# A change to a kernel

A Trainium2 kernel in raw Bass. Each change is traced through the code before it is run; then its result is given, and at the end why.

## The inputs

The reference program's inputs, by name, type and shape:

~~~text
x: float32 [2, 192, 64, 64]
L0_conv_w_qkv: float32 [576, 192]
L0_conv_b_qkv: float32 [576]
L0_conv_w_dw: float32 [576, 1, 3, 3]
L0_conv_b_dw: float32 [576]
L0_conv_w_proj: float32 [192, 192]
L0_conv_b_proj: float32 [192]
L0_conv_temperature: float32 [4, 1, 1]
L1_conv_ln_w: float32 [192]
L1_conv_ln_b: float32 [192]
L1_conv_Wq: float32 [192, 192]
L1_conv_Wk: float32 [192, 192]
L1_conv_Wv: float32 [192, 192]
L1_conv_w1: float32 [1]
L1_conv_w2: float32 [1]
~~~

## The kernel

This version passes the check below. Parts that the changes do not touch are left out, as marked.

~~~python
from contextlib import ExitStack
import concourse.bass as bass
from concourse import mybir
F32 = mybir.dt.float32
F16 = mybir.dt.float16
F32R = mybir.dt.float32r
ALU = mybir.AluOpType
ACT = mybir.ActivationFunctionType
AX_X = mybir.AxisListType.X
B, C, HH, WW = 2, 192, 64, 64
N = HH * WW
HEADS, HD = 4, 48
CT, CP = 2, 96
P = 128
HALF = 64
KR = HALF + HD
CH = 512
NCH = N // CH
KT = N // P
NB = 1024
# ... lines 21 to 31 left out
PR = 4
# ... lines 33 to 40 left out
def group_norm_and_store(nc, x, consts, z_dram):
    with ExitStack() as ctx:
        def sb(name, shape, dt=F32):
            return ctx.enter_context(nc.sbuf_tensor(name, shape, dt))
        def sem(name):
            return ctx.enter_context(nc.semaphore(name))
# ... lines 47 to 67 left out
        with nc.Block() as block:
# ... lines 69 to 91 left out
            def _(dve):
# ... lines 93 to 106 left out
                link(dve.tensor_tensor(dev[:, :], mean[:, :], ps[0:CP, 0, 0:NT], ALU.subtract))
                link(dve.tensor_copy(mean[:, :], ps[0:CP, 0, 0:NT]))
                link(dve.tensor_tensor(dev[:, :], dev[:, :], dev[:, :], ALU.mult))
                dve.tensor_tensor(var[:, :], mv[:, :, 1], dev[:, :], ALU.add).then_inc(asked, 1)
                dve.wait_ge(summed, 2)
                dve.wait_ge(asked, 2)
                dve.tensor_scalar(var[:, :], ps[0:CP, 1, 0:NT], 1e-5, None, ALU.add).then_inc(pow_asked, 1)
                dve.wait_ge(powed, 2)
                dve.wait_ge(pow_asked, 1)
                link(dve.scalar_tensor_tensor(out=t[:, :], in0=var[:, :], scalar=-0.5, in1=y[:, :], op0=ALU.mult, op1=ALU.mult))
                link(dve.tensor_tensor(t[:, :], t[:, :], y[:, :], ALU.mult))
                link(dve.scalar_tensor_tensor(out=y[:, :], in0=t[:, :], scalar=1.5, in1=y[:, :], op0=ALU.add, op1=ALU.mult))
# ... lines 119 to 124 stand in the diff
    def next(self):
        self.n += 1
        return self.base + self.n - 1, (self.n - 1) % 2
def layer0(nc, z_dram, w_qkv, vecs, temperature, consts, ss_dram, rn_dram, o_dram):
    with ExitStack() as ctx:
        def sb(name, shape, dt=F32):
            return ctx.enter_context(nc.sbuf_tensor(name, shape, dt))
        def psum(name, shape):
            return ctx.enter_context(nc.psum_tensor(name, shape, F32))
        def sem(name):
            return ctx.enter_context(nc.semaphore(name))
# ... lines 136 to 156 left out
        prob = sb("prob", [P, PR, NB])
# ... lines 158 to 160 left out
        ident = sb("ident", [P, P])
# ... lines 162 to 170 left out
        ps_s = psum("ps_s", [P, 2, NB])
# ... lines 172 to 205 left out
        with nc.Block() as block:
            @block.sync
            def _(sp):
                sp.dma_start(ident[:, :], consts["ident"]).then_inc(const_in, 16)
# ... lines 210 to 224 left out
                def store_block(g, j):
# ... lines 226 to 230 left out
                    sp.sem_inc(o_stored, 1)
# ... lines 232 to 246 left out
                def split_out(slot, k, scores_needed):
                    if scores_needed is not None:
                        sp.wait_ge(scores, scores_needed)
                    for c in range(4):
                        cols = slice(c * NB, (c + 1) * NB)
                        half = slice(c * CH, (c + 1) * CH)
                        sp.wait_ge(unit_op, 8 * k + 2 * c + 2)
                        for dst, src in ((q_a[0:HD], hi[0:HD]), (q_a[HD:2 * HD], hi[0:HD]), (k_a[0:HD], hi[HALF:KR]),
                                         (k_a[2 * HD:P], hi[HALF:HALF + REST])):
                            sp.dma_start(dst[:, slot, cols], src[:, c % 2, :]).then_inc(split_in[c % 2], 16)
# ... lines 257 to 314 left out
            def _(pool):
# ... lines 316 to 323 left out
                def prepare(k, convs):
                    pool.wait_ge(conv_op, CONV_OPS * convs)
                    for c in range(4):
                        cols = slice(c * NB, (c + 1) * NB)
# ... lines 328 to 361 left out
            def _(pe):
# ... lines 363 to 406 left out
                def score(slot, g, a):
# ... lines 408 to 410 left out
                    for n in (a, a + 1):
                        j, m = n // KT, n % KT
                        pe.wait_ge(exped, STEPS * g + n + 1)
                        for h in range(2):
                            cols = slice(j * NB + h * CH, j * NB + (h + 1) * CH)
# ... lines 416 to 487 left out
            def _(dve):
# ... lines 489 to 535 left out
                def split(k, chunks=range(4)):
                    dve.wait_ge(rn_in, 32 * k + 32)
                    for c in chunks:
                        cols = slice(c * NB, (c + 1) * NB)
# ... lines 540 to 566 left out
                def finish(g, j, use):
                    n, bank = use
                    full(n)
                    dve.reciprocal(rden[:, :], ps_h[:, bank, :]).then_inc(help_free, 1)
                    dve.wait_ge(help_free, n + 1)
                    dve.wait_ge(o_stored, NBL * g + j + 1)
                    dve.tensor_tensor(o_s[:, j % 2, :], acc_s[:, :], rden[:, :], ALU.mult).then_inc(o_op, 1)
                dve.sem_inc(acc_free, 2)
                dve.sem_inc(o_op, 1)
                dve.wait_ge(const_in, 16 * NCONST)
                dve.tensor_scalar(tabs[:, :], temp[:, :], -1.0, None, ALU.mult).then_inc(vstep, 1)
# ... lines 578 to 581 left out
                dve.tensor_scalar(tabs[:, :], tabs[:, :], -1.0, SAFE, ALU.mult, ALU.add).then_inc(vstep, 1)
# ... lines 583 to 589 left out
                dve.reciprocal(root[:, :], root[:, :]).then_inc(vstep, 1)
                dve.wait_ge(vstep, 6)
                dve.scalar_tensor_tensor(out=alpha[:, :, 0], in0=temp[:, :], scalar=SPLIT / ROOT, in1=root[:, :],
                                         op0=ALU.mult, op1=ALU.mult).then_inc(vstep, 1)
# ... lines 594 to 690 left out
def layer1(nc, x, o_dram, weights, consts, m_dram, r_dram, res_dram, q_dram, out):
    with ExitStack() as ctx:
        def sb(name, shape, dt=F32, scope=None):
            return (scope or ctx).enter_context(nc.sbuf_tensor(name, shape, dt))
        def psum(name, shape):
            return ctx.enter_context(nc.psum_tensor(name, shape, F32))
        def sem(name):
            return ctx.enter_context(nc.semaphore(name))
        QB = 1024
        NQ = N // QB
# ... lines 701 to 711 stand in the diff
        prob = [gp[:, s, :] for s in range(2)]
# ... lines 713 to 719 stand in the diff
        wv = sb("wv", [CP, CT, C])
        wp = sb("wp", [CP, CT, C])
        pvec = sb("pvec", [CP, CT, 3])
        mixw = sb("mixw", [P, 2])
        mix = sb("mix", [P, 8])
        mtmp = sb("mtmp", [P, 2])
        group = sb("group1", [CP, CP])
        meanm = sb("meanm", [CP, CP])
        ident = sb("ident1", [P, P])
# ... lines 729 to 731 left out
        mhalf = sb("mhalf1", [P, KT])
        tv = sb("tv", [P, KT])
        ty = sb("ty", [P, KT])
        tt = sb("tt", [P, KT])
        nmx = sb("nmx", [P, NQ])
        nbias = sb("nbias", [P, 2, NQ])
        nbmin = sb("nbmin", [P, 2])
        sums = sb("sums", [P, 2, NQ])
        fac = sb("fac", [P, 2, NQ])
# ... lines 741 to 746 stand in the diff
            xg = sb("xg", [CP, CT, N], F32, first)
            o_buf = sb("o_buf", [CP, 4, CT, CH], F32, first)
            x_buf = sb("x_buf", [CP, 4, CT, CH], F32, first)
            sq_buf = sb("sq_buf", [CP, 2, CT, CH], F32, first)
        kst = sb("kst", [P, RT, N], F32R)
# ... lines 752 to 765 stand in the diff
        s_free = sem("s_free")
        stat = sem("stat")
        f_full = sem("f_full")
        wqk_set = sem("wqk_set")
# ... lines 770 to 792 left out
        mx_op = sem("mx_op")
        fac_made = sem("fac_made")
        relued = sem("relued")
        exped = sem("exped1")
        squared = sem("squared")
        c_op = sem("c_op")
# ... lines 799 to 820 stand in the diff
                for dst, src in ((wp, weights["wp"]), (wq, weights["wq"]), (wk, weights["wk"]), (wv, weights["wv"])):
                    sp.dma_start(dst[:, :, :], src).then_inc(const_in, 16)
                sp.dma_start(pvec[:, :, :], weights["pvec"]).then_inc(const_in, 16)
                sp.dma_start(mixw[:, :], weights["mix"].partition_broadcast(P)).then_inc(const_in, 16)
# ... lines 825 to 834 stand in the diff
                            sp.wait_ge(stat, (STAT + NCH) * b + c - 3)
                        cols = slice(c * CH, (c + 1) * CH)
                        for buf, src in ((o_buf, o_dram[b]), (x_buf, x[b])):
                            sp.dma_start(buf[:, s, :, :],
                                         src[:, cols].rearrange("(t p) n -> p t n", p=CP)).then_inc(chunk_in[s], 16)
                    for c in range(NCH):
                        sp.wait_ge(xg_made, NCH * b + c + 1)
                        cols = slice(c * CH, (c + 1) * CH)
                        sp.dma_start(res_dram[b, :, cols].rearrange("(t p) n -> p t n", p=CP), xg[:, :, cols]).then_inc(res_out, 16)
                    sp.wait_ge(s_free, b * PRO + 2 + 24)
# ... lines 845 to 852 left out
                    def place_k(c):
                        cols = slice(c * CH, (c + 1) * CH)
                        s = c % 2
                        sp.wait_ge(xh_made, NCH * b + c + 1)
                        for tile, to, part, t, frm, n in ((0, 0, 0, 0, 0, 96), (0, 96, 0, 1, 0, 32), (1, 0, 0, 1, 32, 64),
# ... lines 858 to 860 left out
                            sp.dma_start(kst[to:to + n, tile, cols].bitcast(F32), xs[frm:frm + n, s, part, t, :].bitcast(F32)).then_inc(k_in[s], 16)
                    def store_q(c):
                        cols = slice(c * CH, (c + 1) * CH)
                        s = c % 2
                        sp.wait_ge(ql_made, NCH * b + c + 1)
                        for part in range(2):
                            for copy in range(2):
                                r0 = (2 * part + copy) * C
                                sp.dma_start(q_dram[r0:r0 + C, cols].rearrange("(t p) n -> p t n", p=CP),
# ... lines 870 to 874 left out
                    store_q(NCH - 1)
                    for s in range(2):
                        sp.wait_ge(q_out[s], 4 * 16 * NCH // 2 * (b + 1))
                    def load_q(row, s):
# ... lines 879 to 912 stand in the diff
            def _(pool):
                pool.memset(mhalf[:, :], -0.5).then_inc(powed, 1)
                pool.wait_ge(powed, 1)
                pool.wait_ge(pow_asked, 1)
                pool.tensor_tensor(mix[:, 6:7], mix[:, 5:6], mhalf[:, 0:1], ALU.pow).then_inc(powed, 1)
                for b in range(B):
# ... lines 919 to 921 left out
                    for c in range(NCH):
                        cols = slice(c * CH, (c + 1) * CH)
                        pool.tensor_tensor(xg[:, :, cols], xg[:, :, cols], g[:, :, cols], ALU.add).then_inc(xg_made, 1)
                    pool.wait_ge(pow_asked, 2 * b + 3)
                    pool.tensor_tensor(ty[:, :], tv[:, :], mhalf[:, :], ALU.pow).then_inc(powed, 1)
                    for c in range(NCH):
# ... lines 928 to 933 stand in the diff
                act.activation(mix[:, 0:2], mixw[:, :], ACT.Exp).then_inc(mix_exp, 1)
                for b in range(B):
                    for c in range(NCH):
                        act.wait_ge(dev_made, NCH * b + c + 1)
                        if c >= 2:
                            act.wait_ge(s_full, b * USE + 16 + c - 1)
                        act.activation(sq_buf[:, c % 2, :, :], g[:, :, c * CH:(c + 1) * CH], ACT.Square).then_inc(sq_made, 1)
                    def high_x(c):
# ... lines 942 to 944 left out
                        act.activation(xs[:, c % 2, 0, :, :], g[:, :, c * CH:(c + 1) * CH], ACT.Copy).then_inc(xh_made, 1)
                    def high_qv(c):
# ... lines 947 to 950 left out
                        act.activation(qst[:, c % 2, 0, :, :], ps_s[0:CP, u % 2, :].rearrange("p (t n) -> p t n", t=CT),
                                       ACT.Copy).then_inc(ph_made, 1)
                        u += 1
                        act.wait_ge(s_full, b * USE + u + 1)
                        act.activation(v_hl[:, 4 * c:4 * c + 4, 0:C], ps_s[:, u % 2, :].rearrange("p (m d) -> p m d", m=4)[:, :, 0:C],
                                       ACT.Copy).then_inc(ph_made, 1)
# ... lines 957 to 959 left out
                            high_qv(c - 1)
                    high_qv(NCH - 1)
                    def relu(row, s, c, first=False):
                        cols = slice(c * QB, (c + 1) * QB)
# ... lines 964 to 978 stand in the diff
                    def factors(row, s):
# ... lines 980 to 1041 stand in the diff
                        n[0] += 1
                        pe.wait_ge(s_free, b * PRO + n[0])
                        return (n[0] - 1) % 2
                    if b:
                        pe.wait_ge(exped, NQ * RB * b)
# ... lines 1047 to 1056 left out
                    for j, src in enumerate((0, 2)):
                        pe.wait_ge(stat, (STAT + NCH) * b + NCH + (2 if j == 0 else 6))
                        pe.matmul(ps_o[0:CP, j * 8:j * 8 + CT], group[:, :], gst[:, src, :], start=True, stop=True).then_inc(f_full, 1)
# ... lines 1060 to 1087 left out
                    def score_half(row, s, j, u, first=False):
# ... lines 1089 to 1091 left out
                        if h == 0:
                            if first and c < 2:
                                pe.wait_ge(s_free, b * PRO + 2 + PRO)
                            else:
                                pe.wait_ge(exped, NQ * (RB * b + row) + c - 1)
                        cols = slice(u * CH, (u + 1) * CH)
                        terms = [(0, 0), (3, 0), (1, 1), (4, 1), (2, 2)]
                        for t, (qt, ktile) in enumerate(terms):
                            ins = pe.matmul(ps_s[:, c % 2, h * CH:(h + 1) * CH], qs[:, s, qt, :], kst[:, ktile, cols],
# ... lines 1101 to 1160 stand in the diff
                    ins.then_inc(mix_op, 1)
                    dve.wait_ge(mix_op, m[0])
                dve.wait_ge(mix_exp, 1)
                mix_step(dve.tensor_tensor(mix[:, 2:3], mix[:, 0:1], mix[:, 1:2], ALU.add))
                mix_step(dve.reciprocal(mix[:, 3:4], mix[:, 2:3]))
                mix_step(dve.tensor_scalar(mix[:, 4:6], mix[:, 0:2], mix[:, 3:4], None, ALU.mult))
                dve.tensor_scalar(mix[:, 5:6], mix[:, 5:6], 1e-30, None, ALU.max).then_inc(pow_asked, 1)
                dve.wait_ge(pow_asked, 1)
                dve.wait_ge(powed, 2)
                mix_step(dve.scalar_tensor_tensor(out=mtmp[:, 0:1], in0=mix[:, 5:6], scalar=-0.5, in1=mix[:, 6:7], op0=ALU.mult, op1=ALU.mult))
                mix_step(dve.tensor_tensor(mtmp[:, 1:2], mtmp[:, 0:1], mix[:, 6:7], ALU.mult))
# ... lines 1172 to 1174 left out
                dve.tensor_scalar(wqk[:, :, :], ps_o[0:CP, 0:CT * C].rearrange("p (t c) -> p t c", t=CT), mix[0:CP, 7:8], None,
                                  ALU.mult).then_inc(wqk_set, 1)
                for b in range(B):
# ... lines 1178 to 1187 left out
                    for c in range(NCH):
                        s = c % 4
                        cols = slice(c * CH, (c + 1) * CH)
# ... lines 1191 to 1195 left out
                        ins.then_inc(s_free, 1)
                        dve.wait_ge(s_free, b * PRO + 2 + n[0])
# ... lines 1198 to 1210 left out
                    dve.tensor_scalar(gst[:, 2, :], ps_o[0:CP, 8:8 + CT], 1e-5, None, ALU.add).then_inc(pow_asked, 1)
# ... lines 1212 to 1216 left out
                    dve.scalar_tensor_tensor(out=gst[:, 3, :], in0=gst[:, 4, :], scalar=1.5, in1=gst[:, 3, :],
                                             op0=ALU.add, op1=ALU.mult).then_inc(g_ready, 1)
                    dve.wait_ge(g_ready, b + 1)
                    for t in range(CT):
                        dve.tensor_scalar(g[:, t, :], xg[:, t, :], gst[:, 0, t:t + 1], gst[:, 3, t:t + 1],
                                          ALU.subtract, ALU.mult).then_inc(g_made, 1)
                    dve.wait_ge(g_made, CT * b + CT)
                    for c in range(NCH):
                        cols = slice(c * CH, (c + 1) * CH)
# ... lines 1226 to 1231 left out
                        dve.sem_inc(s_free, 1)
                    for c in range(NCH):
                        i = full()
                        dve.tensor_copy(vb[0:CP, c * CH:(c + 1) * CH], ps_s[0:CP, i, 0:CH]).then_inc(s_free, 1)
# ... lines 1236 to 1238 left out
                    dve.tensor_scalar(tv[:, :], tv[:, :], 1e-5, None, ALU.add).then_inc(pow_asked, 1)
                    dve.wait_ge(pow_asked, 2 * b + 3)
                    dve.wait_ge(powed, 2 * b + 4)
                    dve.scalar_tensor_tensor(out=tt[:, :], in0=tv[:, :], scalar=-0.5, in1=ty[:, :],
                                             op0=ALU.mult, op1=ALU.mult).then_inc(tok, 1)
                    dve.wait_ge(tok, TOK * b + 1)
                    dve.tensor_tensor(tt[:, :], tt[:, :], ty[:, :], ALU.mult).then_inc(tok, 1)
                    dve.wait_ge(tok, TOK * b + 2)
                    dve.scalar_tensor_tensor(out=ty[:, :], in0=tt[:, :], scalar=1.5, in1=ty[:, :],
                                             op0=ALU.add, op1=ALU.mult).then_inc(tok, 2)
                    dve.wait_ge(r_in, 16 * b + 16)
                    def low_qv(c):
                        i = full()
                        dve.wait_ge(ph_made, 2 * (NCH * b + c) + 1)
                        dve.tensor_tensor(qst[:, c % 2, 1, :, :], ps_s[0:CP, i, :].rearrange("p (t n) -> p t n", t=CT),
                                          qst[:, c % 2, 0, :, :].bitcast(F32), ALU.subtract).then_inc(ql_made, 1)
                        dve.wait_ge(ql_made, NCH * b + c + 1)
                        dve.sem_inc(s_free, 1)
# ... lines 1257 to 1263 stand in the diff
                            dve.scalar_tensor_tensor(out=g[:, t, cols], in0=g[:, t, cols], scalar=pvec[:, t, 1:2],
                                                     in1=rn[0:CP, cols], op0=ALU.mult, op1=ALU.mult).then_inc(ln_op, 1)
                        for t in range(CT):
                            dve.wait_ge(ln_op, LN * b + 4 * c + 1 + t)
                            dve.tensor_scalar(g[:, t, cols], g[:, t, cols], pvec[:, t, 2:3], None, ALU.add).then_inc(ln_op, 1)
# ... lines 1269 to 1271 left out
                    def maximum(row, s, c):
                        at = MX * (RB * b + row)
                        dve.wait_ge(s_full, b * USE + PRO + NQ * row + c + 1)
                        dve.tensor_reduce(nmx[:, c:c + 1], ps_s[:, c % 2, :], AX_X, ALU.max, negate=True).then_inc(mx_op, 1)
                        dve.wait_ge(mx_op, at + 2 * c + 1)
                        dve.tensor_scalar(nbias[:, s, c:c + 1], nmx[:, c:c + 1], mix[:, 6:7], None, ALU.mult).then_inc(mx_op, 1)
# ... lines 1278 to 1283 stand in the diff
                        dve.tensor_tensor(part[:, :], fac[:, s, :], sums[:, s, :], ALU.mult).then_inc(c_op, 1)
# ... lines 1285 to 1360 stand in the diff
    z_dram = nc.dram_tensor("z_scratch", [B, C, N], F32, kind="Internal").ap()
    ss_dram = nc.dram_tensor("ss_scratch", [2, N], F32, kind="Internal").ap()
    rn_dram = nc.dram_tensor("rn_scratch", [2, N], F32, kind="Internal").ap()
    o_dram = nc.dram_tensor("o_scratch", [B * HEADS, HD, N], F32, kind="Internal").ap()
    m_dram = nc.dram_tensor("m_scratch", [1, N], F32, kind="Internal").ap()
    r_dram = nc.dram_tensor("r_scratch", [1, N], F32, kind="Internal").ap()
    res_dram = nc.dram_tensor("res_scratch", [B, C, N], F32, kind="Internal").ap()
    q_dram = nc.dram_tensor("q_scratch", [4 * C, N], F32, kind="Internal").ap()
# ... lines 1369 to 1422 left out
~~~

## The check

Each version is built for the chip and then run in the instruction-level simulator with its race detector on. The run must end, and the outputs must be finite and agree with the reference within bounds. A version can fail by a data race, a semaphore race, a deadlock, NaN or inf, wrong values, a read of memory that it has not written, or a refusal by the build. The simulator fills memory that was never written with NaN and refuses most reads of bytes that still belong to an earlier tile.

## Change 1, to the kernel above

~~~diff
--- before.py
+++ after.py
@@ -119,6 +119,10 @@
                 for i in range(NT):
                     dve.tensor_scalar(xin[:, i, :], xin[:, i, :], mean[:, i:i + 1], y[:, i:i + 1],
                                       ALU.subtract, ALU.mult).then_inc(z_made, 1)
+GAIN = 64.0
+FARTHEST = 14.0
+SPAN = 8192.0
+REACH = 5
 class Uses:
     def __init__(self, base):
         self.base, self.n = base, 0
@@ -701,11 +705,10 @@
         RB = KT
         GR = 4
         NG = KT // GR
-        TR = 3
-        TU = NG + 1
         PRO = 8 * 3 + 16
         USE = PRO + RB * NQ
-        MX, CO = 2 * NQ + 1, 4
+        MX, CO = 2 * NQ + 4, 5
+        KC = KT // NQ
         RT = 2 * C // P
         gp = sb("gp", [P, CT, N])
         g = gp[0:CP, :, :]
@@ -713,7 +716,7 @@
         vb = sb("vb", [P, N])
         rn = sb("rn", [P, N])
         sqr = [vb, rn]
-        v_hl = sb("v_hl", [P, KT, 2 * C], F32R)
+        v_hl = sb("v_hl", [P, KT, 2 * C], F16)
         wq = sb("wq", [CP, CT, C])
         wk = sb("wk", [CP, CT, C])
         wqk = sb("wqk", [CP, CT, C])
@@ -741,6 +744,12 @@
         part = sb("part", [P, NQ])
         total = sb("total", [P, 1])
         coef = sb("coef", [P, 2, NQ])
+        m1 = sb("m1", [P, 2])
+        inv = sb("inv", [P, 2])
+        back = sb("back", [P, 2])
+        reach = sb("reach", [CP, CT, 4])
+        scale_v = sb("scale_v", [CP, C])
+        unscale = sb("unscale", [CP, CT])
         ob = sb("ob", [P, C])
         ob_lo = sb("ob_lo", [P, C])
         with ExitStack() as first:
@@ -752,14 +761,16 @@
         with ExitStack() as second:
             xs = sb("xs", [CP, 2, 2, CT, CH], F32R, second)
             qst = sb("qst", [CP, 2, 2, CT, CH], F32R, second)
-        at_hi = sb("at_hi", [P, 4, GR * P], F32R)
-        at_lo = sb("at_lo", [P, 4, GR * P], F32R)
+        at_hi = sb("at_hi", [P, 2, KT, P], F16)
+        at_lo = sb("at_lo", [P, 2, KT, P], F16)
+        p_hi = sb("p_hi", [P, N], F16)
+        p_lo = sb("p_lo", [P, N], F16)
         qs = sb("qs", [P, 2, 2 * RT, P], F32R)
         res = sb("res", [CP, 2, CT, P])
         ot = sb("ot", [CP, 2, CT, P])
         ps_s = psum("ps_s1", [P, 2, QB])
-        ps_t = psum("ps_t1", [P, TR, CH])
-        ps_o = psum("ps_o1", [P, CH])
+        ps_t = psum("ps_t1", [P, 2, CH])
+        ps_o = psum("ps_o1", [P, 2 * CH])
         const_in = sem("const_in1")
         chunk_in = [sem(f"chunk_in{i}") for i in range(4)]
         s_full = sem("s_full")
@@ -799,22 +810,19 @@
         p_made = sem("p_made")
         t_full = sem("t_full")
         hi_made = sem("hi_made")
-        t_free = sem("t_free")
+        lo_made = sem("lo_made1")
+        turned = [sem(f"turned{i}") for i in range(NQ)]
+        reach_op = sem("reach_op")
+        reach_full = sem("reach_full")
         w_done = sem("w_done")
         ob_lo_made = sem("ob_lo_made")
         ob_made = sem("ob_made")
         res_in = [sem(f"res_in{i}") for i in range(2)]
-        ot_out = sem("ot_out")
-        ot_stored = sem("ot_stored")
+        ot_made = sem("ot_made")
+        ot_out = [sem(f"ot_out{i}") for i in range(2)]
         NCONST = 9
         STAT, TOK, LN = 8, 4, 4 * NCH
         FUSE = 2
-        def place(q, j):
-            return j if q >= 1 and j < 2 else j + 1
-        def turn(b, row, at):
-            return TU * (RB * b + row) - 1 + at
-        def turn_bank(at):
-            return (at + TR - 1) % TR
         with nc.Block() as block:
             @block.sync
             def _(sp):
@@ -825,10 +833,9 @@
                 sp.dma_start(group[:, :], consts["group"]).then_inc(const_in, 16)
                 sp.dma_start(meanm[:, :], consts["mean"]).then_inc(const_in, 16)
                 sp.dma_start(ident[:, :], consts["ident"]).then_inc(const_in, 16)
-                sp.sem_inc(ot_stored, 2)
                 def image(b):
                     if b:
-                        sp.wait_ge(w_done, 4 + NG * RB * b)
+                        sp.wait_ge(w_done, NG * RB * b)
                     for c in range(NCH):
                         s = c % 4
                         if c >= 4:
@@ -879,34 +886,47 @@
                         sp.wait_ge(s_full, b * USE + PRO + NQ * (row - 1))
                         sp.dma_start(qs[:, s, :, :].bitcast(F32), q_dram[:, bass.ds(row * P, P)].rearrange("(t p) n -> p t n", p=P)
                                      ).then_inc(qs_in[s], 16)
-                    def load_res(row, s):
-                        sp.wait_ge(ot_stored, RB * b + row + 1)
+                    def load_res(row, s, first=False):
+                        if not first:
+                            sp.wait_ge(ot_made, RB * b + row - 1)
                         sp.dma_start(res[:, s, :, :], res_dram[b, :, bass.ds(row * P, P)].rearrange("(t p) n -> p t n", p=CP)
                                      ).then_inc(res_in[s], 16)
-                    def store(row, s, at=2):
-                        sp.wait_ge(t_free, TR + turn(b, row + 1, at) + 1)
+                    def store(row, s):
+                        sp.wait_ge(ot_made, RB * b + row + 1)
                         sp.dma_start(out[b, :, bass.ds(row * P, P)].rearrange("(t p) n -> p t n", p=CP),
-                                     ot[:, s, :, :]).then_inc(ot_out, 16)
-                        sp.wait_ge(ot_out, 16 * (RB * b + row) + 16)
-                        sp.sem_inc(ot_stored, 1)
+                                     ot[:, s, :, :]).then_inc(ot_out[s], 16)
+                    def turn_chunk(row, s, c, first=False):
+                        cols = slice(c * QB, (c + 1) * QB)
+                        if not first:
+                            sp.wait_ge(w_done, NG * (RB * b + row - 2) + 2 * c + 2)
+                        sp.wait_ge(hi_made, NQ * (RB * b + row) + c + 1)
+                        sp.dma_start_transpose(at_hi[:, s, c * KC:(c + 1) * KC, :], p_hi[:, cols]).then_inc(turned[c], 16)
+                        sp.wait_ge(lo_made, NQ * (RB * b + row) + c + 1)
+                        sp.dma_start_transpose(at_lo[:, s, c * KC:(c + 1) * KC, :], p_lo[:, cols]).then_inc(turned[c], 16)
+                    def slot(t, s, first=False, more_q=True):
+                        for c in range(NQ):
+                            turn_chunk(t, s, c, first and t < 2 and b == 0)
+                            if c == 0:
+                                if more_q:
+                                    load_q(t + 2, s)
+                                if not first:
+                                    store(t - 2, s)
+                                load_res(t, s, first and b == 0)
                     for s in range(2):
                         sp.wait_ge(k_in[s], 6 * 16 * NCH // 2 * (b + 1))
                     load_q(0, 0)
                     load_q(1, 1)
-                    load_q(2, 0)
-                    load_res(0, 0)
+                    slot(0, 0, True)
+                    slot(1, 1, True)
                     with sp.Fori(0, RB // 2 - 2) as r:
-                        for s in range(2):
-                            row = 2 * r + s
-                            load_q(row + 3, 1 - s)
-                            load_res(row + 1, 1 - s)
-                            store(row, s)
-                    for row in range(RB - 4, RB):
-                        if row + 3 < RB:
-                            load_q(row + 3, (row + 3) % 2)
-                        if row + 1 < RB:
-                            load_res(row + 1, (row + 1) % 2)
-                        store(row, row % 2, 2 if row + 1 < RB else 0)
+                        slot(2 * r + 2, 0)
+                        slot(2 * r + 3, 1)
+                    slot(RB - 2, 0, more_q=False)
+                    slot(RB - 1, 1, more_q=False)
+                    for row in (RB - 2, RB - 1):
+                        store(row, row % 2)
+                    for s in range(2):
+                        sp.wait_ge(ot_out[s], 16 * RB // 2 * (b + 1))
                 for b in range(B):
                     image(b)
             @block.gpsimd
@@ -928,6 +948,14 @@
                         pool.wait_ge(xh_made, NCH * b + c + 1)
                         pool.tensor_tensor(xs[:, c % 2, 1, :, :], g[:, :, c * CH:(c + 1) * CH],
                                            xs[:, c % 2, 0, :, :].bitcast(F32), ALU.subtract).then_inc(xl_made, 1)
+                    def lows(row, s):
+                        for c in range(NQ):
+                            cols = slice(c * QB, (c + 1) * QB)
+                            pool.wait_ge(hi_made, NQ * (RB * b + row) + c + 1)
+                            pool.tensor_tensor(p_lo[:, cols], prob[s][:, cols], p_hi[:, cols], ALU.subtract).then_inc(lo_made, 1)
+                    with pool.Fori(0, RB // 2) as r:
+                        lows(2 * r, 0)
+                        lows(2 * r + 1, 1)
             @block.scalar
             def _(act):
                 act.wait_ge(const_in, 16 * NCONST)
@@ -964,15 +992,15 @@
                         act.wait_ge(mx_op, MX * (RB * b + row) + 2 * c + 1)
                         if not first:
                             act.wait_ge(p_made, NQ * (RB * b + row - 2) + c + 1)
-                        act.activation(sqr[s][:, cols], ps_s[:, c % 2, :], ACT.Relu).then_inc(relued, 1)
+                        act.activation(sqr[s][:, cols], ps_s[:, c % 2, :], ACT.Relu, scale=GAIN).then_inc(relued, 1)
                     def square(row, s, c):
                         cols = slice(c * QB, (c + 1) * QB)
                         act.wait_ge(relued, NQ * (RB * b + row) + c + 1)
-                        act.activation(sqr[s][:, cols], sqr[s][:, cols], ACT.Square).then_inc(squared, 1)
-                    def exp_piece(row, s, c, at=None):
+                        act.activation(sqr[s][:, cols], sqr[s][:, cols], ACT.Square, scale=inv[:, s:s + 1]).then_inc(squared, 1)
+                    def exp_piece(row, s, c, first=False):
                         act.wait_ge(mx_op, MX * (RB * b + row) + 2 * c + 2)
-                        if at is not None:
-                            act.wait_ge(t_full, turn(b, row - 2, at) + 1)
+                        if not first:
+                            act.wait_ge(lo_made, NQ * (RB * b + row - 2) + c + 1)
                         act.activation(prob[s][:, c * QB:(c + 1) * QB], ps_s[:, c % 2, :], ACT.Exp,
                                        bias=nbias[:, s, c:c + 1], scale=mix[:, 6:7],
                                        accum_out=sums[:, s, c:c + 1]).then_inc(exped, 1)
@@ -980,62 +1008,50 @@
                         act.wait_ge(mx_op, MX * (RB * b + row) + MX)
                         act.activation(fac[:, s, :], nbias[:, s, :], ACT.Exp,
                                        bias=nbmin[:, s:s + 1], scale=-1.0).then_inc(fac_made, 1)
-                    def high_group(row, j, at):
-                        act.wait_ge(t_full, turn(b, row, at) + 1)
-                        act.wait_ge(w_done, NG * (RB * b + row) + j + 1)
-                        act.activation(at_hi[:, j % 4, :], ps_t[:, turn_bank(at), :], ACT.Copy).then_inc(hi_made, 1)
-                    def slot(t, s, q, new, old, last):
-                        def high(j):
-                            if q >= 0:
-                                high_group(t - 1, j, place(q, j))
-                        def fresh(row, c, sb_):
-                            exp_piece(row, sb_, c, place(q, 2 * c + 1) if q >= 0 else None)
-                        high(0)
-                        if old:
-                            exp_piece(t, s, NQ - 1, place(q - 1, 2 * NQ - 1) if q >= 1 else None)
-                            factors(t, s)
-                        high(1)
-                        high(2)
-                        if old:
-                            square(t, s, NQ - 1)
-                        for c in range(NQ):
-                            if c == 1:
-                                high(5)
-                            if c == 2:
-                                high(6)
-                                high(7)
-                            if new:
-                                relu(t + 1, 1 - s, c, q < 0)
-                            if c == 0:
-                                high(3)
-                            if new and c < NQ - 1:
-                                fresh(t + 1, c, 1 - s)
-                            if c == 0:
-                                high(4)
-                            if new and c < NQ - 1:
-                                square(t + 1, 1 - s, c)
+                    def slot(t, s, new=True, first=False, older=False):
+                        exp_piece(t, s, NQ - 1, older)
+                        factors(t, s)
+                        square(t, s, 0)
+                        square(t, s, 1)
+                        if new:
+                            relu(t + 1, 1 - s, 0, first)
+                        square(t, s, 2)
+                        if new:
+                            exp_piece(t + 1, 1 - s, 0, first)
+                        square(t, s, 3)
+                        if new:
+                            for c in range(1, NQ):
+                                relu(t + 1, 1 - s, c, first)
+                                if c < NQ - 1:
+                                    exp_piece(t + 1, 1 - s, c, first)
+                    fresh = b == 0
                     for c in range(NQ):
-                        relu(0, 0, c, True)
+                        relu(0, 0, c, fresh)
                         if c < NQ - 1:
-                            exp_piece(0, 0, c)
-                            square(0, 0, c)
-                    slot(0, 0, -1, True, True, False)
-                    slot(1, 1, 0, True, True, False)
+                            exp_piece(0, 0, c, fresh)
+                    slot(0, 0, True, fresh, fresh)
+                    slot(1, 1, True, False, fresh)
                     with act.Fori(0, RB // 2 - 2) as r:
-                        slot(2 * r + 2, 0, 1, True, True, False)
-                        slot(2 * r + 3, 1, 1, True, True, False)
-                    slot(RB - 2, 0, 1, True, True, False)
-                    slot(RB - 1, 1, 1, False, True, False)
-                    slot(RB, 0, 1, False, False, True)
+                        slot(2 * r + 2, 0)
+                        slot(2 * r + 3, 1)
+                    slot(RB - 2, 0)
+                    slot(RB - 1, 1, False)
             @block.tensor
             def _(pe):
                 pe.wait_ge(const_in, 16 * NCONST)
-                pe.sem_inc(w_done, 4)
                 for o in range(CT):
                     for t in range(CT):
                         ins = pe.matmul(ps_o[0:CP, o * C:(o + 1) * C], wq[:, t, o * CP:(o + 1) * CP], wk[:, t, :],
                                         start=(t == 0), stop=(t == CT - 1))
                 ins.then_inc(f_full, 1)
+                pe.wait_ge(reach_op, REACH)
+                for t in range(CT):
+                    pe.matmul(ps_t[0:CP, 0, 0:C], meanm[:, :], g[:, t, 0:C], start=(t == 0), stop=(t == CT - 1))
+                for o in range(CT):
+                    for t in range(CT):
+                        ins = pe.matmul(ps_t[0:CP, 1, o * 8:o * 8 + 2], g[:, t, o * CP:(o + 1) * CP], meanm[:, 0:2],
+                                        start=(t == 0), stop=(t == CT - 1))
+                ins.then_inc(reach_full, 1)
                 for b in range(B):
                     n = [0]
                     def pair_free():
@@ -1101,60 +1117,71 @@
                                             start=(t == 0), stop=(t == len(terms) - 1))
                         if h == 1:
                             ins.then_inc(s_full, 1)
-                    def transpose_group(row, s, j, at):
-                        pe.wait_ge(t_free, turn(b, row, at) + 1)
-                        if j % 2 == 0:
-                            pe.wait_ge(p_made, NQ * (RB * b + row) + j // 2 + 1)
+                    def weigh_group(row, s, u, first=False):
+                        if u == 0 and not first:
+                            pe.wait_ge(ob_made, RB * b + row - 1)
+                        if u % 2 == 0:
+                            pe.wait_ge(turned[u // 2], 32 * (RB * b + row + 1))
                         for m in range(GR):
-                            cols = slice((j * GR + m) * P, (j * GR + m + 1) * P)
-                            ins = pe.transpose(ps_t[:, turn_bank(at), m * P:(m + 1) * P], prob[s][:, cols], ident[:, :])
-                        ins.then_inc(t_full, 1)
-                    def weigh_group(row, j, at):
-                        pe.wait_ge(t_free, TR + turn(b, row, at) + 1)
-                        if j == 0:
-                            pe.wait_ge(ob_made, RB * b + row + 1)
-                        for m in range(GR):
-                            kt = j * GR + m
+                            kt = u * GR + m
                             for t, (a, wide) in enumerate(((at_hi, 2 * C), (at_lo, C))):
-                                ins = pe.matmul(ps_o[:, 0:wide], a[:, j % 4, m * P:(m + 1) * P], v_hl[:, kt, 0:wide],
+                                ins = pe.matmul(ps_o[:, s * CH:s * CH + wide], a[:, s, kt, :], v_hl[:, kt, 0:wide],
                                                 start=(kt == 0 and t == 0), stop=(kt == KT - 1 and t == 1))
                         ins.then_inc(w_done, 1)
-                    def turn_output(row, at):
-                        pe.wait_ge(ob_made, RB * b + row + 2)
-                        pe.wait_ge(t_free, turn(b, row + 1, at) + 1)
+                    def turn_output(row, s, first=False):
+                        if not first:
+                            pe.wait_ge(ot_made, RB * b + row - 1)
+                        pe.wait_ge(ob_made, RB * b + row + 1)
                         for t in range(CT):
-                            ins = pe.transpose(ps_t[0:CP, turn_bank(at), t * P:(t + 1) * P], ob[:, t * CP:(t + 1) * CP], ident[:, :])
+                            ins = pe.transpose(ps_t[0:CP, s, t * P:(t + 1) * P], ob[:, t * CP:(t + 1) * CP], ident[:, :])
                         ins.then_inc(t_full, 1)
-                    def slot(t, s, j, q, new):
-                        for g in range(2):
-                            transpose_group(t - 1, 1 - s, g, place(q, g))
+                    def slot(t, s, j, new=True, out=True, first=False):
                         for u in range(NG):
                             if new:
                                 score_half(t + 1, 1 - s, j, u)
-                            if u == 0 and q >= 1:
-                                turn_output(t - 2, 2)
-                            if u + 2 < NG:
-                                transpose_group(t - 1, 1 - s, u + 2, place(q, u + 2))
-                            weigh_group(t - 1, u, place(q, u))
+                            if u == 1 and out:
+                                turn_output(t - 2, s, first)
+                            weigh_group(t - 1, 1 - s, u, first)
                     for s in range(2):
                         pe.wait_ge(k_in[s], 6 * 16 * NCH // 2 * (b + 1))
+                    fresh = b == 0
                     for row in range(2):
                         for u in range(NG):
                             score_half(row, row, 0, u, row == 0)
-                    slot(1, 1, 1, 0, True)
-                    with pe.Fori(0, RB // 2 - 2) as r:
-                        slot(2 * r + 2, 0, r + 1, 1, True)
-                        slot(2 * r + 3, 1, r + 2, 1, True)
-                    slot(RB - 2, 0, RB // 2 - 1, 1, True)
-                    slot(RB - 1, 1, 0, 1, False)
-                    slot(RB, 0, 0, 1, False)
-                    turn_output(RB - 1, 0)
+                    slot(1, 1, 1, True, False, fresh)
+                    slot(2, 0, 1, True, True, fresh)
+                    slot(3, 1, 2, True, True, fresh)
+                    with pe.Fori(0, RB // 2 - 3) as r:
+                        slot(2 * r + 4, 0, r + 2)
+                        slot(2 * r + 5, 1, r + 3)
+                    slot(RB - 2, 0, RB // 2 - 1)
+                    slot(RB - 1, 1, 0, False)
+                    slot(RB, 0, 0, False)
+                    turn_output(RB - 1, 1)
             @block.vector
             def _(dve):
                 dve.sem_inc(s_free, 2)
-                dve.sem_inc(ob_made, 1)
-                dve.sem_inc(t_free, TR)
                 dve.wait_ge(const_in, 16 * NCONST)
+                k = [0]
+                def reach_step(ins):
+                    k[0] += 1
+                    ins.then_inc(reach_op, 1)
+                    dve.wait_ge(reach_op, k[0])
+                reach_step(dve.scalar_tensor_tensor(out=reach[:, :, 0:2], in0=pvec[:, :, 1:3], scalar=-1.0, in1=pvec[:, :, 1:3],
+                                                    op0=ALU.mult, op1=ALU.max))
+                reach_step(dve.scalar_tensor_tensor(out=reach[:, :, 2:3], in0=reach[:, :, 0:1], scalar=FARTHEST,
+                                                    in1=reach[:, :, 1:2], op0=ALU.mult, op1=ALU.add))
+                reach_step(dve.scalar_tensor_tensor(out=g[:, :, 0:C], in0=wv[:, :, :], scalar=-1.0, in1=wv[:, :, :],
+                                                    op0=ALU.mult, op1=ALU.max))
+                for t in range(CT):
+                    reach_step(dve.tensor_scalar(g[:, t, 0:C], g[:, t, 0:C], reach[:, t, 2:3], None, ALU.mult))
+                dve.wait_ge(reach_full, 1)
+                reach_step(dve.tensor_scalar(scale_v[:, :], ps_t[0:CP, 0, 0:C], 1e-30, C / SPAN, ALU.max, ALU.mult))
+                reach_step(dve.reciprocal(scale_v[:, :], scale_v[:, :]))
+                for t in range(CT):
+                    dve.tensor_tensor(wv[:, t, :], wv[:, t, :], scale_v[:, :], ALU.mult)
+                    ins = dve.tensor_scalar(unscale[:, t:t + 1], ps_t[0:CP, 1, t * 8:t * 8 + 1], 1e-30, C / SPAN, ALU.max, ALU.mult)
+                reach_step(ins)
                 m = [0]
                 def mix_step(ins):
                     m[0] += 1
@@ -1257,7 +1284,7 @@
                         i = full()
                         dve.wait_ge(ph_made, 2 * (NCH * b + c) + 2)
                         dve.tensor_tensor(v_hl[:, 4 * c:4 * c + 4, C:2 * C], ps_s[:, i, :].rearrange("p (m d) -> p m d", m=4)[:, :, 0:C],
-                                          v_hl[:, 4 * c:4 * c + 4, 0:C].bitcast(F32), ALU.subtract).then_inc(s_free, 1)
+                                          v_hl[:, 4 * c:4 * c + 4, 0:C], ALU.subtract).then_inc(s_free, 1)
                     for c in range(NCH):
                         cols = slice(c * CH, (c + 1) * CH)
                         for t in range(CT):
@@ -1278,6 +1305,12 @@
                         if c == NQ - 1:
                             dve.wait_ge(mx_op, at + 2 * NQ)
                             dve.tensor_reduce(nbmin[:, s:s + 1], nbias[:, s, :], AX_X, ALU.min).then_inc(mx_op, 1)
+                            dve.wait_ge(mx_op, at + 2 * NQ + 1)
+                            dve.tensor_scalar(m1[:, s:s + 1], nbmin[:, s:s + 1], mix[:, 7:8], -1.0, ALU.mult, ALU.min).then_inc(mx_op, 1)
+                            dve.wait_ge(mx_op, at + 2 * NQ + 2)
+                            dve.reciprocal(inv[:, s:s + 1], m1[:, s:s + 1]).then_inc(mx_op, 1)
+                            dve.scalar_tensor_tensor(out=back[:, s:s + 1], in0=m1[:, s:s + 1], scalar=1.0 / (GAIN * GAIN),
+                                                     in1=m1[:, s:s + 1], op0=ALU.mult, op1=ALU.mult).then_inc(mx_op, 1)
                     def coefficients(row, s):
                         at = CO * (RB * b + row)
                         dve.wait_ge(fac_made, RB * b + row + 1)
@@ -1285,76 +1318,75 @@
                         dve.wait_ge(c_op, at + 1)
                         dve.tensor_reduce(total[:, :], part[:, :], AX_X, ALU.add).then_inc(c_op, 1)
                         dve.wait_ge(c_op, at + 2)
+                        dve.tensor_tensor(total[:, :], total[:, :], back[:, s:s + 1], ALU.mult).then_inc(c_op, 1)
+                        dve.wait_ge(c_op, at + 3)
                         dve.reciprocal(total[:, :], total[:, :]).then_inc(c_op, 1)
-                        dve.wait_ge(c_op, at + 3)
+                        dve.wait_ge(c_op, at + 4)
                         dve.tensor_scalar(coef[:, s, :], fac[:, s, :], total[:, 0:1], mix[:, 4:5], ALU.mult, ALU.mult).then_inc(c_op, 1)
-                        dve.wait_ge(c_op, at + 4)
+                        dve.wait_ge(c_op, at + 5)
                     def combine(row, s, c):
                         cols = slice(c * QB, (c + 1) * QB)
                         dve.wait_ge(squared, NQ * (RB * b + row) + c + 1)
                         dve.scalar_tensor_tensor(out=prob[s][:, cols], in0=prob[s][:, cols], scalar=coef[:, s, c:c + 1],
                                                  in1=sqr[s][:, cols], op0=ALU.mult, op1=ALU.add).then_inc(p_made, 1)
-                    def low_group(row, j, at):
-                        dve.wait_ge(hi_made, NG * (RB * b + row) + j + 1)
-                        dve.tensor_tensor(at_lo[:, j % 4, :], ps_t[:, turn_bank(at), :], at_hi[:, j % 4, :].bitcast(F32),
-                                          ALU.subtract).then_inc(t_free, 1)
-                    def copy_output(row):
-                        dve.wait_ge(w_done, 4 + NG * (RB * b + row) + NG)
-                        dve.tensor_copy(ob_lo[:, :], ps_o[:, C:2 * C]).then_inc(ob_lo_made, 1)
+                    def high(row, s, c, first=False):
+                        cols = slice(c * QB, (c + 1) * QB)
+                        dve.wait_ge(p_made, NQ * (RB * b + row) + c + 1)
+                        if not first:
+                            dve.wait_ge(turned[c], 32 * (RB * b + row))
+                        dve.tensor_copy(p_hi[:, cols], prob[s][:, cols]).then_inc(hi_made, 1)
+                    def copy_output(row, s):
+                        dve.wait_ge(w_done, NG * (RB * b + row) + NG)
+                        dve.tensor_scalar(ob_lo[:, :], ps_o[:, s * CH + C:s * CH + 2 * C], back[:, s:s + 1], None,
+                                          ALU.mult).then_inc(ob_lo_made, 1)
                         dve.wait_ge(ob_lo_made, RB * b + row + 1)
-                        dve.tensor_tensor(ob[:, :], ps_o[:, 0:C], ob_lo[:, :], ALU.add).then_inc(ob_made, 1)
-                    def add_output(row, s, j, at):
-                        dve.wait_ge(t_full, turn(b, row + 1, at) + 1)
+                        dve.scalar_tensor_tensor(out=ob[:, :], in0=ps_o[:, s * CH:s * CH + C], scalar=back[:, s:s + 1],
+                                                 in1=ob_lo[:, :], op0=ALU.mult, op1=ALU.add).then_inc(ob_made, 1)
+                    def add_output(row, s, j):
+                        dve.wait_ge(t_full, RB * b + row + 1)
                         dve.wait_ge(res_in[s], 16 * (RB // 2 * b + j + 1))
-                        dve.wait_ge(ot_stored, RB * b + row + 1)
-                        dve.tensor_tensor(ot[:, s, :, :], ps_t[0:CP, turn_bank(at), 0:CT * P].rearrange("p (t n) -> p t n", t=CT),
-                                          res[:, s, :, :], ALU.add).then_inc(t_free, 1)
-                    def slot(t, s, j, q, new, old):
-                        def low(g):
-                            if q >= 0:
-                                low_group(t - 1, g, place(q, g))
-                        if q >= 1:
-                            copy_output(t - 2)
-                        low(0)
-                        if old:
-                            coefficients(t, s)
-                        low(1)
-                        if q >= 1:
-                            add_output(t - 2, s, j, 2)
-                        if old:
-                            combine(t, s, 0)
-                        low(2)
+                        if b or not isinstance(j, int) or j > 0:
+                            dve.wait_ge(ot_out[s], 16 * (RB // 2 * b + j))
+                        for t in range(CT):
+                            ins = dve.scalar_tensor_tensor(out=ot[:, s, t, :], in0=ps_t[0:CP, s, t * P:(t + 1) * P],
+                                                           scalar=unscale[:, t:t + 1], in1=res[:, s, t, :],
+                                                           op0=ALU.mult, op1=ALU.add)
+                        ins.then_inc(ot_made, 1)
+                    def slot(t, s, j, new=True, out=True, first=False):
+                        if out:
+                            copy_output(t - 2, s)
+                        coefficients(t, s)
+                        combine(t, s, 0)
+                        high(t, s, 0, first)
+                        if out:
+                            add_output(t - 2, s, j)
                         if new:
                             maximum(t + 1, 1 - s, 0)
-                        if old:
-                            combine(t, s, 1)
-                        low(3)
-                        if old:
-                            combine(t, s, 2)
-                        low(4)
+                        combine(t, s, 1)
+                        high(t, s, 1, first)
                         if new:
                             maximum(t + 1, 1 - s, 1)
-                        if old:
-                            combine(t, s, 3)
-                        low(5)
-                        low(6)
+                        combine(t, s, 2)
+                        high(t, s, 2, first)
+                        combine(t, s, 3)
+                        high(t, s, 3, first)
                         if new:
                             maximum(t + 1, 1 - s, 2)
-                        low(7)
-                        if new:
                             maximum(t + 1, 1 - s, 3)
                     for c in range(NQ):
                         maximum(0, 0, c)
-                    slot(0, 0, 0, -1, True, True)
-                    slot(1, 1, 0, 0, True, True)
-                    with dve.Fori(0, RB // 2 - 2) as r:
-                        slot(2 * r + 2, 0, r, 1, True, True)
-                        slot(2 * r + 3, 1, r, 1, True, True)
-                    slot(RB - 2, 0, RB // 2 - 2, 1, True, True)
-                    slot(RB - 1, 1, RB // 2 - 2, 1, False, True)
-                    slot(RB, 0, RB // 2 - 1, 1, False, False)
-                    copy_output(RB - 1)
-                    add_output(RB - 1, 1, RB // 2 - 1, 0)
+                    slot(0, 0, 0, True, False, b == 0)
+                    slot(1, 1, 0, True, False)
+                    slot(2, 0, 0)
+                    slot(3, 1, 0)
+                    with dve.Fori(0, RB // 2 - 3) as r:
+                        slot(2 * r + 4, 0, r + 1)
+                        slot(2 * r + 5, 1, r + 1)
+                    slot(RB - 2, 0, RB // 2 - 2)
+                    slot(RB - 1, 1, RB // 2 - 2, False)
+                    for row in (RB - 2, RB - 1):
+                        copy_output(row, row % 2)
+                        add_output(row, row % 2, RB // 2 - 1)
 TILE_BLOCKS = [(0, 4), (8, 9), (1, 5), (2, 6), (10, 11), (3, 7)]
 def build(nc, a, out):
     consts = {k: a[k] for k in ("group", "mean", "ident", "ones_blk", "den_sel")}
~~~

### Trace

1. Hunks, in order.
- Constants GAIN, FARTHEST, SPAN, REACH appear.
- MX = 2·4+4 = 12, CO = 5, KC = 8; the `place`/`turn` helpers go.
- v_hl, at_hi, at_lo become F16; p_hi, p_lo, m1, inv, back, reach, scale_v, unscale are new.
- ps_t becomes 2 banks, ps_o 2 banks.
- Semaphores lo_made, turned[4], reach_op, reach_full, ot_made, ot_out[2] replace t_free, ot_stored.
- SP transposes p_hi/p_lo by DMA; Pool makes p_lo.
- ACT scales relu and square; PE drops its probability transposes and alternates ps_o banks.
- DVE adds the reach setup, m1/inv/back, `high`, and scaled outputs.

2. PSUM: ps_s 2·1024·4 = 8 KiB (4 banks), ps_t 2 banks, ps_o 2 banks, 8 in all. One weigh group is 384 columns inside a 512-column bank. It fits exactly.

3. SBUF, bytes per partition. gp 32768, vb and rn 32768, v_hl 24576: 90112. Scoped area: kst 49152, at_hi and at_lo 32768, p_hi and p_lo 16384, qs 6144, res and ot 4096: 108544. The five weight tiles are 7680 and the printed rest about 4.4 KiB. The sum is about 210.8 thousand against about 212,800; lines 729-731 are left out, so the total cannot be finished. Growth is about 3 KiB: the scope previously peaked at 80 KiB (kst plus xs and qst) and now reaches 106, while v_hl gives back 24. No refusal follows.

4. Reach setup. DVE increments reach_op for two reach steps, the absolute weights and two multiplications: 5 = REACH. PE waits 5, reads g and meanm after const_in 16·9, writes ps_t, and raises reach_full; DVE waits for that. The two column groups in ps_t bank 1 run one after the other, so a second start does not cut an open group. scale_v is written before its reciprocal under a wait, and wv and unscale follow. All the bytes have writers.

5. Is p_hi overwritten under the DMA? `high` waits `turned[c]` at 32·row before rewriting, thus both transposes of the previous row are complete. Row 0 of image 0 skips it; row 1 waits 32; row 0 of image 1 waits 32·RB. Pool's p_lo write follows hi_made of the same row, and so inherits that wait. PE waits 32·(row+1), which includes both DMAs, with no later pair able to start before it. All transposes are 2-byte and on SP, one stream, as the Trainium skill's DMA page asks.

6. at_hi slot reuse: `turn_chunk` waits w_done NG·(row-2)+2c+2. For row 2, c=0 that is 2: groups 0 and 1, kt 0..7, precisely KC tiles. at_hi lies over xs/x_buf and at_lo over qst/sq_buf; image 1's loads wait w_done NG·RB, and image 0's turns follow scores plus k_in and q_out. Ordered.

7. Does `slot(3, 1, 2, True, True, fresh)` let row 2 overwrite ps_o bank 0 without a wait? `first` skips `pe.wait_ge(ob_made, 1)` for row 2. But slot 2 already ran `turn_output(0, 0)`, whose `pe.wait_ge(ob_made, RB * b + row + 1)` is 1. PE passed it earlier in program order. Closed. ob itself is rewritten only after `add_output` waited t_full of the previous row.

8. Deadlock, middle slot t. DVE's copy_output(t-2) needs PE slot t-1 finished, which needs scores of row t up to chunk 3, hence exped of chunks 0 and 1 of row t; their maxima are in DVE slot t-1. add_output(t-2) needs turn_output(t-2) at u=1 of PE slot t, after only chunk 0 of row t+1. SP's load_q(t+2) waits for all scores of t+1; PE slot t needs only turned counts of row t-1 and load_q(t+1), already issued. ACT does square 1 before relu(t+1,0), and square 2 before exp(t+1,0), matching DVE's order. No cycle. ot_out waits: row 2r+2 uses j = r+1, equal to the earlier stores of that parity.

9. mx_op: eight for the chunks, then nbmin, m1, inv, back make 12. `factors` waits MX·row+12, so ACT's later squares see inv. inv[:, s] for row t+2 is rewritten in DVE slot t+1, after combine(t,3) waited on squared. That one holds.

10. Is back[:, s] held as long? It has two columns, by row parity. Its writer is `maximum(row, s, NQ-1)`: `out=back[:, s:s + 1]`. DVE slot t-1, with parity 1-s, calls `maximum(t + 1, 1 - s, 3)` in its own terms, that is, row t and parity s. The first instruction of slot t is `copy_output(t - 2, s)`, reading `back[:, s:s + 1]`. Run it:
- before slot 0: maximum(0,0,3) writes back[0] = row 0;
- slot 0: coefficients(0) reads row 0; maximum(1,1,3) writes back[1];
- slot 1: coefficients(1); maximum(2,0,3) writes back[0] = row 2;
- slot 2: copy_output(0,0) reads back[0], now row 2.
Middle: slot 16 copies row 14 with row 16's value. Only rows RB-2 and RB-1, which have no row two later, get their own.

11. Does the value matter? sqr is (GAIN·relu·inv)², with inv = 1/m1, and coef divides by back = m1²/GAIN². Row t-2 in ps_o therefore carries GAIN²/m1(t-2)² and must be multiplied by its own back. The code yields a factor (m1(t)/m1(t-2))² per partition. m1 = min(nbmin·mix7, -1) comes from each query's largest score, differing between queries unless every maximum is under the -1 clamp. coefficients uses the proper row, so nothing cancels. The inputs' scale is not printed, leaving the clamp as the one escape.

12. Would it be reported as a race? Writer and reader are on DVE, with mx_op and later waits between them, so the order is definite and merely wrong. The bytes are finite and written.

13. Forecast: the orderings and counts examined close; the stale-row scale hits 30 of 32 row blocks per image on every schedule. Finite outputs with attention terms mis-scaled are expected, unless scores stay beneath the clamp or the bound is loose.

Verdict before the run: it gives wrong values (chance of passing: 8 in 100).

### Result

The version failed with a data race.

~~~text
RaceCondition: Single-core race (core 0)
READ(back) without proper synchronization with prior op WRITE(back) which is DVE instruction #909, but this READ is only synchronized with DVE instructions through #907.
Prior Instruction I-15296 : DVE TensorScalarPtr out=[dt.float32@back_set:[[2, 128], [1, 1]]] in=[dt.float32@m1_set:[[2, 128], [1, 1]], 0.000244140625, dt.float32@m1_set:[[2, 128], [1, 1]]] op0=AluOpType.mult reverse0=False op1=AluOpType.mult reverse1=False apply_transpose=False is_tensor_scalar_addr=False is_scalar_tensor_tensor=True is_tensor_tensor_scan=False negate_second_output=False  update:S[mx_op]++1
Current Instruction I-15298 : DVE TensorScalarPtr wait:S[w_done]>=8 out=[dt.float32@ob_lo_set:[[192, 128], [1, 192]]] in=[dt.float32@ps_o1_set+192:[[1024, 128], [1, 192]], dt.float32@back_set:[[2, 128], [1, 1]]] op0=AluOpType.mult reverse0=False op1=AluOpType.bypass reverse1=False apply_transpose=False is_tensor_scalar_addr=False is_scalar_tensor_tensor=False is_tensor_tensor_scan=False negate_second_output=False  update:S[ob_lo_made]++1
~~~

## Trying a fix

Step 10 found this: DVE #909 is row 2's `back` write, and the read waiting w_done>=8 is `copy_output(0, 0)`. No wait covers #909, contrary to step 12. A wait alone would keep row 2's value; writing `back` in `coefficients`, after that copy, cures both.

~~~diff
--- before.py
+++ after.py
@@ -708,5 +708,5 @@
         PRO = 8 * 3 + 16
         USE = PRO + RB * NQ
-        MX, CO = 2 * NQ + 4, 5
+        MX, CO = 2 * NQ + 3, 6
         KC = KT // NQ
         RT = 2 * C // P
@@ -1310,6 +1310,4 @@
                             dve.wait_ge(mx_op, at + 2 * NQ + 2)
                             dve.reciprocal(inv[:, s:s + 1], m1[:, s:s + 1]).then_inc(mx_op, 1)
-                            dve.scalar_tensor_tensor(out=back[:, s:s + 1], in0=m1[:, s:s + 1], scalar=1.0 / (GAIN * GAIN),
-                                                     in1=m1[:, s:s + 1], op0=ALU.mult, op1=ALU.mult).then_inc(mx_op, 1)
                     def coefficients(row, s):
                         at = CO * (RB * b + row)
@@ -1317,12 +1315,14 @@
                         dve.tensor_tensor(part[:, :], fac[:, s, :], sums[:, s, :], ALU.mult).then_inc(c_op, 1)
                         dve.wait_ge(c_op, at + 1)
+                        dve.scalar_tensor_tensor(out=back[:, s:s + 1], in0=m1[:, s:s + 1], scalar=1.0 / (GAIN * GAIN),
+                                                 in1=m1[:, s:s + 1], op0=ALU.mult, op1=ALU.mult).then_inc(c_op, 1)
                         dve.tensor_reduce(total[:, :], part[:, :], AX_X, ALU.add).then_inc(c_op, 1)
-                        dve.wait_ge(c_op, at + 2)
+                        dve.wait_ge(c_op, at + 3)
                         dve.tensor_tensor(total[:, :], total[:, :], back[:, s:s + 1], ALU.mult).then_inc(c_op, 1)
-                        dve.wait_ge(c_op, at + 3)
+                        dve.wait_ge(c_op, at + 4)
                         dve.reciprocal(total[:, :], total[:, :]).then_inc(c_op, 1)
-                        dve.wait_ge(c_op, at + 4)
+                        dve.wait_ge(c_op, at + 5)
                         dve.tensor_scalar(coef[:, s, :], fac[:, s, :], total[:, 0:1], mix[:, 4:5], ALU.mult, ALU.mult).then_inc(c_op, 1)
-                        dve.wait_ge(c_op, at + 5)
+                        dve.wait_ge(c_op, at + 6)
                     def combine(row, s, c):
                         cols = slice(c * QB, (c + 1) * QB)
~~~

Each `back` column now holds row t from `coefficients(t)` until `coefficients(t + 2)`, which follows `copy_output(t)`. The wait for at + 3 covers its write; `m1` stays put until slot t+1. `MX` becomes 11 and `CO` 6, matching the increments, and `factors` still covers `inv`. No memory is added. The remaining risk is a later fault in image 1 or the numeric bounds, which the first stop hid. Chance of passing: 84 in 100.

The patched version passed the check.

The passing run confirms that the race on `back` is gone and that `MX` 11 and `CO` 6 fit the increments; the version was not run on a chip. The patch cures the fault: the write is awaited, and it now follows the copy that needs the old value. It gives up only an early write: `back` is now made within `coefficients`, whose chain is one instruction longer. No other printed place needs mending.

## Why change 1 failed

The deciding rule is the simulator's: a read on DVE needs a wait or an explicit drain that covers the earlier write, even on the same engine. The Trainium skill's VectorE page agrees on the danger: the DRAIN after each DVE op does not make a same-engine read-after-write safe, and a semaphore is one cure that it names. DVE's last `mx_op` wait before the copy is `at + 2 * NQ + 2`, which covers `m1` alone. Before the change `copy_output` read only `ps_o` and `ob_lo`, under its waits for `w_done` and `ob_lo_made`.

A chip is exposed too: that page measured stale per-partition scalar operands between consecutive DVE ops. If the write does land first, row 2's scale is applied to row 0 (not run).

The trace in hindsight. Step 12 went wrong. Step 10 had the exact pair, but step 12 said "mx_op and later waits between them, so the order is definite". Both being on DVE was taken as order, and the waits were not listed. Counting `mx_op` would have shown it: nbmin is the ninth increment, m1 the tenth, inv the eleventh, back the twelfth, and DVE's last wait is for the tenth. Step 13's "orderings and counts examined close" falls with it: without a wait, the copy's first read of `back`, into `ob_lo`, may come before or after the write lands.

Step 9 counted the 12 correctly, but followed it only to ACT's `factors`, not to DVE's own reads.

Step 8 has a slip that does not bear on the fault: `load_q(t + 2, s)` waits for `s_full` at `NQ * (row - 1)` past `PRO`, which is the scores through row t, not those of t+1.

The stale value of steps 10 and 11 stands in the failing code as well: rows 0 to 29 of each image would take the scale of the row two later, at least in the copy's second read of `back`, which follows the wait for `ob_lo_made`. The patched version does not have it. Wrong values were never seen in a run, because the race stopped it first.

To carry over. When DVE writes bytes that a later DVE instruction reads, find before each read a wait that covers the write, either directly or through another engine that waited for it, as `fac_made` did for `coefficients` in the failing version. Program order on the engine does not stand in for it.
